# A change to a kernel

A Trainium2 kernel in raw Bass. Each change is traced through the code before it is run; then its result is given, and at the end why.

## The inputs

The reference program's inputs, by name, type and shape:

~~~text
x: float32 [32, 56, 128]
ctx_768: float32 [32, 1500, 96]
g_xattn: float32 [4]
g_ffn: float32 [4]
L0_xattn_Wq: float32 [128, 128]
L0_xattn_bq: float32 [128]
L0_xattn_Wk: float32 [96, 128]
L0_xattn_bk: float32 [128]
L0_xattn_Wv: float32 [96, 128]
L0_xattn_bv: float32 [128]
L0_xattn_Wo: float32 [128, 128]
L0_xattn_bo: float32 [128]
L0_xattn_ln_gamma: float32 [128]
L0_xattn_ln_beta: float32 [128]
L0_ffn_gate_w: float32 [128, 64]
L0_ffn_gate_b: float32 [64]
L0_ffn_w1: float32 [64, 128, 512]
L0_ffn_b1: float32 [64, 512]
L0_ffn_w2: float32 [64, 512, 128]
L0_ffn_b2: float32 [64, 128]
L1_xattn_Wq: float32 [128, 1024]
L1_xattn_Wk: float32 [96, 1024]
L1_xattn_Wv: float32 [96, 1024]
L1_xattn_Wo: float32 [1024, 128]
L1_xattn_bo: float32 [128]
L1_ffn_router_w: float32 [128, 16]
L1_ffn_wg_r: float32 [16, 128, 32]
L1_ffn_wu_r: float32 [16, 128, 32]
L1_ffn_wd_r: float32 [16, 32, 128]
L1_ffn_wg_s: float32 [2, 128, 64]
L1_ffn_wu_s: float32 [2, 128, 64]
L1_ffn_wd_s: float32 [2, 64, 128]
L2_xattn_W_d2v: float32 [128, 96]
L2_xattn_b_d2v: float32 [128]
L2_xattn_W_img: float32 [128, 128]
L2_xattn_b_img: float32 [128]
L2_xattn_W_txt: float32 [128, 128]
L2_xattn_b_txt: float32 [128]
L2_xattn_W_att0: float32 [64, 128]
L2_xattn_b_att0: float32 [64]
L2_xattn_W_att1: float32 [64, 128]
L2_xattn_b_att1: float32 [64]
L2_xattn_W_f1: float32 [512, 256]
L2_xattn_b_f1: float32 [512]
L2_xattn_W_f2: float32 [128, 512]
L2_xattn_b_f2: float32 [128]
L2_ffn_gate_w: float32 [128, 8]
L2_ffn_sw_gate: float32 [128, 128]
L2_ffn_sw_up: float32 [128, 128]
L2_ffn_sw_down: float32 [128, 128]
L2_ffn_ew_gate: float32 [8, 128, 128]
L2_ffn_ew_up: float32 [8, 128, 128]
L2_ffn_ew_down: float32 [8, 128, 128]
L3_xattn_Wq: float32 [128, 128]
L3_xattn_bq: float32 [128]
L3_xattn_Wk: float32 [96, 128]
L3_xattn_bk: float32 [128]
L3_xattn_Wv: float32 [96, 128]
L3_xattn_bv: float32 [128]
L3_xattn_Wo: float32 [128, 128]
L3_xattn_bo: float32 [128]
L3_ffn_w1: float32 [512, 128]
L3_ffn_b1: float32 [512]
L3_ffn_w2: float32 [128, 512]
L3_ffn_b2: float32 [128]
~~~

## The kernel

This version passes the check below. Parts that the changes do not touch are left out, as marked.

~~~python
from contextlib import ExitStack
import numpy as np
import concourse.bass as bass
from concourse import mybir
F32 = mybir.dt.float32
F32R = mybir.dt.float32r
BF16 = mybir.dt.bfloat16
I16 = mybir.dt.int16
I32 = mybir.dt.int32
U32 = mybir.dt.uint32
ALU = mybir.AluOpType
ACT = mybir.ActivationFunctionType
AX = mybir.AxisListType
B, NQ, D = 32, 56, 128
NK, DC = 1500, 96
T = B * NQ
CH = 448
NCH = T // CH
TT = 112
NT = T // TT
H = 16
HQ = H * NQ
# ... lines 23 to 25 left out
KT, KP = 12, 125
KA = DC + 1
# ... lines 28 to 31 left out
class Signal:
    def __init__(self, nc, name):
        self.sem = nc.alloc_semaphore(name)
        self.base = 0
    def at(self, n):
        return self.base + n
class Core:
    def __init__(self, nc, ctx, d, out):
        self.nc, self.ctx, self.d, self.out = nc, ctx, d, out
        self.ps = ctx.enter_context(nc.psum_tensor("ps", [128, 8, 512], F32))
# ... lines 42 to 55 left out
    def sig(self, name):
        s = Signal(self.nc, f"{name}_{self.part}")
        self.signals.append(s)
        return s
    def new_signals(self, later=False):
        nc, old = self.nc, self.signals
        if later:
            self.done += old
        elif old:
            with nc.Block() as block:
                @block.gpsimd
                def _(pool):
                    nc.clear_and_free_semaphores([s.sem for s in old])
# ... lines 69 to 76 stand in the diff
        self.squared = self.sig("squared")
        self.var_ready = self.sig("var_ready")
        self.std_ready = self.sig("std_ready")
        self.inverse_ready = self.sig("inverse_ready")
        self.inverse_spread = self.sig("inverse_spread")
    def linker(self, eng, which):
        s = self.step[which]
        def link(ins):
            ins.then_inc(s.sem, 1)
            s.base += 1
            eng.wait_ge(s.sem, s.base)
# ... lines 88 to 92 left out
def v(core, name, p=128):
    n = VECS.index(name)
    return core.vec[0:p, n:n + 1]
def start_up(core):
    nc, d = core.nc, core.d
    loaded, g_in = core.sig("loaded"), core.sb("g_in", [128, 8])
    consts, zeroed = core.sig("consts"), core.sig("zeroed")
    with nc.Block() as block:
# ... lines 101 to 116 left out
        def _(pool):
            nc.gpsimd.memset(core.ident[:, :], 0.0).then_inc(zeroed.sem, 1)
            pool.wait_ge(zeroed.sem, 1)
            nc.gpsimd.affine_select(out=core.ident[:, :], in_=core.ident[:, :], compare_op=ALU.not_equal,
                                    fill=1.0, base=0, pattern=[[-1, 128]],
# ... lines 122 to 124 left out
            for j in range(2):
                nc.gpsimd.affine_select(out=core.sum_row[:, j, :].rearrange("p (g c) -> p g c", c=32),
                                        in_=core.sum_row[:, j, :].rearrange("p (g c) -> p g c", c=32),
                                        compare_op=ALU.not_equal, fill=1.0, base=-((DH + 1) * j + DH),
                                        pattern=[[-32, 4], [0, 32]],
                                        channel_multiplier=1).then_inc(consts.sem, 1)
def layer_norm(core, src, dst, tag, finish=None, loads=None, gated=None, aside=None, fills=None, room=None):
    nc, ps = core.nc, core.ps
# ... lines 133 to 136 left out
    done, core.done = core.done, []
    with ExitStack() as ctx:
# ... lines 139 to 144 left out
        with nc.Block() as block:
            if loads:
                @block.sync
                def _(sp):
                    loads(sp)
# ... lines 150 to 157 left out
            def _(pe):
                for c in range(NCH):
                    if gated:
                        pe.wait_ge(added.sem, added.at(c + 1))
                    nc.tensor.matmul(ps[:, c, 0:CH], core.J[:, :], src[:, columns(c)],
                                     start=True, stop=True).then_inc(mean.sem, 1)
                for c in range(NCH):
# ... lines 165 to 170 left out
                for c in range(NCH):
# ... lines 172 to 179 left out
            def _(act):
# ... lines 181 to 183 left out
                for c in range(NCH):
# ... lines 185 to 187 left out
                nc.scalar.activation(sd[:, :], ps[0:TT, 4, 0:NT], ACT.Sqrt, bias=core.eps[0:TT, :]).then_inc(std.sem, 1)
            @block.vector
            def _(dve):
# ... lines 191 to 198 left out
                for c in range(NCH):
# ... lines 200 to 206 left out
                dve.wait_ge(cen.sem, cen.at(NCH))
# ... lines 208 to 219 left out
def context_statistics(core, rk, amax, csum):
    nc, d = core.nc, core.d
    with ExitStack() as ctx:
# ... lines 223 to 225 left out
        half = core.sb("cs_half", [KP, 2, KT, D // 2], F32, ctx)
# ... lines 227 to 233 left out
        with nc.Block() as block:
# ... lines 235 to 245 left out
            def _(pool):
                nc.gpsimd.memset(ct[DC:KA, :, :], 1.0).then_inc(ones_row.sem, 1)
                pool.sem_inc(halved.sem, 2)
# ... lines 249 to 255 left out
            def _(pe):
                pe.sem_inc(projected.sem, CS)
# ... lines 258 to 269 left out
            def _(act):
                act.sem_inc(squared.sem, 2)
                act.sem_inc(summed.sem, CS)
                act.wait_ge(ones_row.sem, 1)
                with act.Fori(0, B // CS) as i:
                    for s in range(CS):
                        act.wait_ge(ct_in[s].sem, 16 * i + 16)
                        act.wait_ge(summed.sem, CS * i + s + CS)
                        nc.scalar.activation(junk[:, :], ct[:, s, :], ACT.Copy,
                                             accum_out=csum[:, bass.ds(CS * i + s, 1)]).then_inc(summed.sem, 1)
# ... lines 280 to 287 left out
            def _(dve):
                link = core.linker(dve, "dve")
                dve.sem_inc(reduced.sem, 2)
                dve.sem_inc(maxed.sem, CS)
# ... lines 292 to 305 left out
def l2_norm_queries(core, qp, qn):
    nc, d = core.nc, core.d
    w_in = core.sig("l2q_w_in")
    mm1, qpd, sqd, mm2, nrm, inverted, spread = (core.sig(f"l2q_{n}") for n in (
        "mm", "qp", "sq", "sum", "norm", "inverted", "spread"))
    with ExitStack() as ctx:
# ... lines 312 to 316 left out
        with nc.Block() as block:
# ... lines 318 to 321 left out
            def _(pe):
                pe.wait_ge(w_in.sem, 16)
                for c in range(NCH):
                    nc.tensor.matmul(core.ps[:, c, 0:CH], wq[:, :], core.xn[:, c * CH:(c + 1) * CH],
                                     start=True, stop=True).then_inc(mm1.sem, 1)
                for c in range(NCH):
# ... lines 328 to 333 left out
                for c in range(NCH):
# ... lines 335 to 340 left out
            def _(act):
                for c in range(NCH):
                    s = slice(c * CH, (c + 1) * CH)
                    act.wait_ge(qpd.sem, c + 1)
                    nc.scalar.activation(x2[:, s], qp[:, s], ACT.Square).then_inc(sqd.sem, 1)
# ... lines 346 to 348 left out
            def _(dve):
                link = core.linker(dve, "dve")
                for c in range(NCH):
                    dve.wait_ge(mm1.sem, c + 1)
                    nc.vector.tensor_scalar(qp[:, c * CH:(c + 1) * CH], core.ps[:, c, 0:CH],
                                            v(core, "L0_bq"), None, ALU.add).then_inc(qpd.sem, 1)
                dve.wait_ge(qpd.sem, NCH)
# ... lines 356 to 358 left out
                for c in range(NCH):
                    s = slice(c * CH, (c + 1) * CH)
                    dve.wait_ge(spread.sem, c + 1)
                    link(nc.vector.tensor_tensor(qn[:, s], qp[:, s], core.ps[:, c, 0:CH], ALU.mult))
HB = B // 2
NP = HB // 2
QV = H // 4 * NQ
def fold_weights(core, L, M, N, cq, scale, keep_max, dh, values, norm=None):
    nc, d, ps = core.nc, core.d, core.ps
    with ExitStack() as c2:
        w_in, m_mm, m_sb = (core.sig(f"{L}_{n}") for n in ("w_in", "fold_mm", "fold_sb"))
        loads = []
        if N is not None:
            wva = core.sb(f"{L}_wva", [dh, H, KA], F32, c2)
            wo = core.sb(f"{L}_wo", [dh, H, D], F32, c2)
            loads += [(wva[:, :, :], "WvA"), (wo[:, :, :], "Wo")]
        if keep_max:
            wqt = core.sb(f"{L}_wqt", [dh, H, D], F32, c2)
            wka = core.sb(f"{L}_wka", [dh, H, KA], F32, c2)
            bqh = core.sb(f"{L}_bqh", [dh, H], F32, c2)
            loads += [(wqt[:, :, :], "WqT"), (wka[:, :, :], "WkAT"), (bqh[:, :], "bqh")]
        else:
            loads += [(M[:, :, :], "WkBD")]
        if values:
            loads += [(values[0][:, :], "WvE"), (values[1][:, :, :], "WoE")]
        nw = 16 * len(loads)
        def load(sp):
            for dst, name in loads:
# ... lines 387 to 390 left out
        with nc.Block() as block:
            if not norm:
                block.sync(load)
            if N is None and not keep_max:
                return
            @block.tensor
            def _(pe):
                pe.wait_ge(w_in.sem, nw)
                for h in range(H):
                    g, k = h // 4, h % 4
                    mm = nc.tensor.matmul(ps[0:KA, 4 + g, k * D:(k + 1) * D], wva[:, h, :], wo[:, h, :],
                                          start=True, stop=True)
                    if keep_max:
                        mm = nc.tensor.matmul(ps[:, g, k * KA:(k + 1) * KA], wqt[:, h, :], wka[:, h, :],
                                              start=True, stop=True)
                mm.then_inc(m_mm.sem, 1)
                if keep_max:
                    pe.wait_ge(m_sb.sem, 4)
                    for h in range(H):
                        mm = nc.tensor.matmul(ps[0:KA, 0, h:h + 1], wka[:, h, :], bqh[:, h:h + 1],
# ... lines 411 to 413 left out
            def _(dve):
                dve.wait_ge(m_mm.sem, 1)
                if keep_max:
                    for g in range(4):
                        nc.vector.tensor_copy(M[:, 4 * g:4 * g + 4, :].rearrange("p h n -> p (h n)"),
                                              ps[:, g, 0:4 * KA]).then_inc(m_sb.sem, 1)
                for g in range(4):
                    nc.vector.tensor_copy(N[:, 4 * g:4 * g + 4, :].rearrange("p h n -> p (h n)"),
                                          ps[0:KA, 4 + g, :]).then_inc(m_sb.sem, 1)
                if keep_max:
# ... lines 424 to 476 stand in the diff
PAIRS = H // 2
def in_parts(link, nc, parts, rest, src):
    for n, part in enumerate(parts):
        link(nc.vector.tensor_copy(part, src))
        if n < 2:
            link(nc.vector.tensor_tensor(rest, src, part, ALU.subtract))
            src = rest
# ... lines 484 to 489 left out
def attention_normed(core, L, qn, bo, rk, bit, image):
    nc, d, ps = core.nc, core.d, core.ps
    S = {n: core.sig(f"{L}_{n}").sem for n in NORMED_SIGNALS}
    KEYS_AT, VALUES_AT, IMAGE_AT_ = (0, 2, 6), (1, 3, 5, 7), (4, 8, 10)
    PICK_AT, SPREAD_AT, PROJECT_AT = 9, 9, 11
    with ExitStack() as ctx:
# ... lines 496 to 503 left out
        CT = [sb(f"ct{s}", [KA, NK]) for s in range(3)]
        turn, WK, WVE, WOE = sb("turn", [D, D]), sb("wk", [KA, D]), sb("wve", [KA, D]), sb("woe", [128, 4, D])
# ... lines 506 to 521 left out
        def queries(b):
            return QS[b.r % 6][:, 0:HQ].rearrange("p (m j q) -> p m j q", j=2, q=NQ)
# ... lines 524 to 535 left out
        with nc.Block() as block:
            @block.sync
            def _(sp):
                def place_keys(b, part):
                    made = (S["keys_first"], S["keys_second"], S["keys_third"])[part]
                    sp.wait_ge(made, b.lin(3, 3))
# ... lines 542 to 545 left out
                def store_image(b, c):
                    sp.wait_ge(S["img_seen"], b.lin(3, c + 1))
                    sp.dma_start(image.first[b.r:b.r + 1, :, columns(c)]
# ... lines 549 to 580 left out
            def _(pool):
                for t in CT:
                    nc.gpsimd.memset(t[DC:KA, :], 1.0).then_inc(S["ones_row"], 1)
# ... lines 584 to 592 left out
                def place_queries(b):
                    if b.r >= 6:
                        pool.wait_ge(S["scored"], b.lin(12, -60))
                    for u, (_, part) in enumerate(PRODUCTS):
                        for j in range(2):
                            r0 = u + NPROD * DH * j
                            pool.dma_start(queries(b)[r0:r0 + NPROD * DH:NPROD, :, j, :],
# ... lines 600 to 754 left out
            def _(act):
# ... lines 756 to 765 left out
                def copy_sums(b):
# ... lines 767 to 769 left out
                    nc.scalar.activation(UE[:, b.r % 4, :], ps[:, 4, 0:QV], ACT.Copy).then_inc(S["u_copied"], 1)
                def widen(b):
# ... lines 772 to 774 left out
                    for n in range(2):
                        nc.scalar.activation(wide[:, n, :].rearrange("p (c g d) -> p c g d", c=2, g=4),
                                             RC[:, 2 * n:2 * n + 2, :].unsqueeze(3).to_broadcast([2 * NQ, 2, 4, 32]),
                                             ACT.Copy).then_inc(S["sums_widened"], 1)
# ... lines 779 to 805 left out
            def _(dve):
# ... lines 807 to 812 left out
                def copy_values(b, g):
# ... lines 814 to 816 left out
                    nc.vector.tensor_copy(by_head(VS[b.r % 2])[:, 3 * H * g:3 * H * (g + 1), 0:DH],
# ... lines 818 to 831 left out
                def see_image(b, c):
# ... lines 833 to 837 left out
                    nc.vector.tensor_reduce(image.most[:, g:g + 1], image_bank(c), AX.X, ALU.max)
                    nc.vector.tensor_reduce(image.least[:, g:g + 1], image_bank(c), AX.X, ALU.min
# ... lines 840 to 853 left out
                def add_out(b):
                    dve.wait_ge(S["projected"], pair(b) + 1)
                    o = core.OT[:, b.lin(NQ, 0):b.lin(NQ, 2 * NQ)]
                    nc.vector.scalar_tensor_tensor(out=o, in0=ps[:, 5, 0:2 * NQ], scalar=bo, in1=o,
# ... lines 858 to 898 left out
                def chunks(t):
                    return t.rearrange("p (c n) -> p c n", c=NCH)
                in_parts(link, nc, [chunks(t[:, :]) for t in qparts],
                         chunks(P[:, :, :].rearrange("p s n -> p (s n)")), ps[:, 0:NCH, 0:CH])
                dve.wait_ge(S["q_zeroed"], 6)
                dve.sem_inc(S["q_split"], 1)
# ... lines 905 to 918 left out
QT = HQ // 128
CG = (3 * QT + 1) // 2
WIDE = {"raw_in0": 16 * NP, "raw_in1": 16 * NP, "hi_in0": 16 * NP, "hi_in1": 16 * NP,
        "keys_split0": 3 * NP, "keys_split1": 3 * NP, "rows_in0": 16 * NP, "rows_in1": 16 * NP,
        "qb_ready0": NP, "qb_ready1": NP, "ctr_in0": 16 * NP, "ctr_in1": 16 * NP,
        "chunk_scored": 2 * CG * NP, "chunk_maxed": 2 * CG * NP, "max_ready": 2 * NP,
        "max_negated": 2 * NP, "max_in0": 16 * NP, "max_in1": 16 * NP,
        "scored": 24 * NP, "exped": 24 * NP + 2, "weighed": 24 * NP + 2, "u_copied": 2 * NP + 1,
# ... lines 927 to 934 stand in the diff
    M = core.sb(f"{L}_M", [D, H, KA], F32, outer)
    cq = core.sb(f"{L}_cq", [KA, H], F32, outer)
    S = {n: core.sig(f"{L}_{n}") for n in [*WIDE, "ones_set"]}
    with outer:
        fold_weights(core, L, M, N, cq, scale, True, 64, None, norm)
# ... lines 940 to 953 stand in the diff
    CR = [sb(f"cr{s}", [DC, NK], F32R) for s in range(2)]
    QH = [sb(f"qh{s}", [KA, HQ], F32R) for s in range(2)]
    QL = [sb(f"ql{s}", [DC, HQ], F32R) for s in range(2)]
    CH = [sb(f"ch{s}", [KA, NK], F32R) for s in range(2)]
    CL = [sb(f"cl{s}", [DC, NK], F32R) for s in range(2)]
    CN = [sb(f"cn{s}", [KP, KT, KA]) for s in range(2)]
    P = sb("p", [KP, 2, HQ])
    RAW = [sb(f"raw{s}", [DC, NK]) for s in range(2)]
    UE = sb("ue", [KA, HQ])
    UN = sb("un", [DC, H, 2, NQ])
    mp = sb("mp", [128, 3 * QT])
    mu = sb("mu", [128, QT])
    mc = sb("mc", [128, HB, QT])
    dn, dr = (qp[DC:DC + 8, n, 0:TT] for n in range(2))
# ... lines 968 to 974 left out
    U = ps[0:KA, 4:6, 0:HALF]
# ... lines 976 to 981 left out
    def batch(ap, i, s):
        return ap[bass.ds(2 * i + s + b0, 1), :, :].rearrange("o p n -> (o p) n")
    def negated(i, s):
        return mc[:, bass.ds(2 * i + s, 1), :].rearrange("p o n -> p (o n)")
    def folded(i, s):
        return qp[0:DC, bass.ds(2 * i + s, 1), :].rearrange("p o n -> p (o n)")
    def image_part(t, i, c):
        return t[bass.ds(2 * i + (c // 3 + b0), 1), :, c % 3 * 500:(c % 3 + 1) * 500].rearrange("o p n -> (o p) n")
    def image_column(t, i, c):
        return t[:, bass.ds(6 * i + (c + 3 * b0), 1)]
    def groups_by(k):
        return k // KT * CG + min(k % KT + 1, CG)
    def pairs(eng, body, last=1):
        body(0, False, True, True)
        with eng.Fori(1, NP - last) as i:
# ... lines 997 to 1011 left out
    def loads(sp):
        for s in range(2):
            raw_keys(sp, 0, s)
            rows(sp, 0, s)
    def rounded_loads(pool):
        for s in range(2):
            first_pass_keys(pool, 0, s)
        for s in range(2):
# ... lines 1020 to 1029 stand in the diff
                sp.wait_ge(*at("den_inverted", 2 * i + s + 1))
                sp.dma_start(den.rearrange("o (t n) -> (o t) n", t=8), dr).then_inc(S["den_stored"].sem, 16)
                sp.wait_ge(*at("den_stored", 32 * i + 16 * s + 16))
                sp.dma_start(RB[:, :], den.to_broadcast([DC, HQ])).then_inc(S["den_in"].sem, 16)
            def body(i, prev, nxt, after):
                if prev:
                    invert(i - 1, 1)
# ... lines 1037 to 1047 left out
        def _(pool):
# ... lines 1049 to 1065 left out
            def max_row(i, s):
                pool.wait_ge(*at("max_negated", 2 * i + s + 1))
                pool.dma_start(QH[s][DC:KA, :], negated(i, s)).then_inc(S[f"max_in{s}"].sem, 16)
            def norm(i, s):
                pool.wait_ge(*at("den_in", 32 * i + 16 * s + 16))
                nc.gpsimd.tensor_tensor(UN[:, :, s, :], heads(UE[0:DC, :]), heads(RB[:, :]), ALU.mult
                                        ).then_inc(S["u_normed"].sem, 1)
            for s in range(2):
                first_pass_inputs(0, s, False)
            for s in range(2):
# ... lines 1076 to 1083 stand in the diff
                    if s == 0 and prev:
                        norm(i - 1, 1)
                    if s == 1:
                        norm(i, 0)
                    if nxt:
                        pool.wait_ge(*at("scored", 24 * i + 12 * s + 12))
                        split_keys(i + 1, s)
                    if after:
                        pool.wait_ge(*at("chunk_scored", 2 * CG * i + 3 * CG + CG * s))
# ... lines 1093 to 1098 left out
        def _(pe):
            def chunks(i, s, k, ahead=False):
# ... lines 1101 to 1103 left out
                if not ahead:
                    pe.wait_ge(*at("chunk_maxed", 2 * CG * i + CG * s + k))
                elif CG * s + k >= 2:
                    pe.wait_ge(*at("chunk_maxed", CG * s + k - 1))
                bank = 0 if ahead and (CG * s + k) % 2 == 1 else 6
                for a in range(2 if k < CG - 1 else 1):
                    t, c = (2 * k + a) // 3, (2 * k + a) % 3
                    mm = nc.tensor.matmul(ps[:, bank + a, 0:500], QB[s][:, t * 128:(t + 1) * 128],
                                          CR[s][:, c * 500:(c + 1) * 500], start=True, stop=True)
                mm.then_inc(S["chunk_scored"].sem, 1)
            def project(i):
                pe.wait_ge(*at("u_normed", 2 * i + 3))
                for h in range(H):
                    mm = nc.tensor.matmul(ps[:, 6, 0:2 * NQ], N[0:DC, h, :],
                                          UN[:, h, :, :].rearrange("p s q -> p (s q)"),
                                          start=(h == 0), stop=(h == H - 1))
# ... lines 1120 to 1144 left out
            def make_image(i, k, nxt):
# ... lines 1146 to 1149 left out
                if nxt:
                    pe.wait_ge(*at("chunk_maxed", 2 * CG * i + 2 * CG + groups_by(k)))
                else:
                    pe.wait_ge(*at("chunk_maxed", 2 * CG * i + 2 * CG))
# ... lines 1154 to 1156 left out
            def aside(i, k, prev, nxt):
                if k == 10 and prev:
                    if nxt:
                        pe.wait_ge(*at("chunk_maxed", 2 * CG * i + 2 * CG + groups_by(k)))
                    project(i - 1)
            def body(i, prev, nxt, after):
                for k in range(24):
                    if nxt:
# ... lines 1165 to 1168 left out
                        if k % KT < CG:
                            chunks(i + 1, k // KT, k % KT)
                    if k % KT:
                        weigh(i, k)
                        aside(i, k, prev, nxt)
                        make_image(i, k, nxt)
                    if k + 2 < 24:
                        score(i, k + 2)
                    elif nxt:
                        score(i + 1, k - 22)
# ... lines 1179 to 1190 stand in the diff
            project(NP - 1)
        @block.scalar
        def _(act):
            act.sem_inc(S["exped"].sem, 2)
            act.sem_inc(S["u_copied"].sem, 1)
            def out(i):
                act.wait_ge(*at("projected", i + 1))
                nc.scalar.activation(core.OT[:, bass.ds((2 * i + b0) * NQ, 2 * NQ)], ps[:, 6, 0:2 * NQ],
                                     ACT.Identity, bias=bo).then_inc(S["out_copied"].sem, 1)
            def copy_sums(i, s):
                act.wait_ge(*at("weighed", 24 * i + 12 * s + 14))
                act.wait_ge(*at("u_normed", 2 * i + s + 1))
                nc.scalar.activation(two(UE[:, :]), U, ACT.Copy).then_inc(S["u_copied"].sem, 1)
            def load_image(i, c):
                act.dma_start(IX[:, :], image_part(image.first, i, c)).then_inc(S["img_in"].sem, 16)
            def value(i, c, again=True):
# ... lines 1207 to 1209 left out
                nc.scalar.activation(IY[:, :], IX[:, :], ACT.Identity, scale=bit.out[:, jin:jin + 1],
                                     bias=v(core, "d2v")).then_inc(S["img_valued"].sem, 1)
            def keep_image(i, c, again):
# ... lines 1213 to 1216 left out
                nc.scalar.activation(IO[c % 2][:, :], ps[:, 7, 0:500], ACT.Copy,
                                     accum_out=image_column(image.sums, i, c)).then_inc(S["img_kept"].sem, 1)
            def store_image(i, c):
                act.wait_ge(*at("img_kept", 6 * i + c + 1))
                act.dma_start(image_part(image.second, i, c), IO[c % 2][:, :]
                              ).then_inc(S[f"img_out{c % 2}"].sem, 16)
            def image_step(i, n, prev, nxt):
                for c, k in enumerate(IMAGE_AT):
                    if n == k + 2:
                        keep_image(i, c, prev or c >= 2)
                    if n == k + 3:
                        store_image(i, c)
                        if c < 5 or nxt:
                            value(i, c + 1) if c < 5 else value(i + 1, 0)
                    if n == k + 4 and (c < 4 or nxt):
# ... lines 1232 to 1241 stand in the diff
                    if n == 12 and prev:
                        out(i - 1)
                    if n == 1 and prev:
                        copy_sums(i - 1, 1)
                    if n == 13:
                        copy_sums(i, 0)
                    act.wait_ge(*at("scored", 24 * i + n + 1))
# ... lines 1249 to 1257 left out
        def _(dve):
            dve.sem_inc(S["weighed"].sem, 2)
            dve.sem_inc(S["u_normed"].sem, 1)
            def chunk_max(i, s, k, ahead=False):
                bank = 0 if ahead and (CG * s + k) % 2 == 1 else 6
                n = 2 if k < CG - 1 else 1
                dve.wait_ge(*at("chunk_scored", 2 * CG * i + CG * s + k + 1))
                nc.vector.tensor_reduce(mp[:, 2 * k:2 * k + n], ps[:, bank:bank + n, 0:500],
                                        AX.X, ALU.max).then_inc(S["chunk_maxed"].sem, 1)
                if k < CG - 1:
                    return
                dve.wait_ge(*at("chunk_maxed", 2 * CG * i + CG * s + CG))
# ... lines 1270 to 1286 left out
            def see_image(i, c):
                dve.wait_ge(*at("img_kept", 6 * i + c + 1))
                nc.vector.tensor_reduce(image_column(image.most, i, c), IO[c % 2][:, :], AX.X, ALU.max)
                nc.vector.tensor_reduce(image_column(image.least, i, c), IO[c % 2][:, :], AX.X, ALU.min
                                        ).then_inc(S["img_seen"].sem, 1)
            def body(i, prev, nxt, after):
                for k in range(24):
                    if nxt and k % KT < CG:
# ... lines 1295 to 1306 left out
            for s in range(2):
                for k in range(CG):
# ... lines 1309 to 1312 left out
    for name, n in WIDE.items():
        S[name].base += n
def by_head(values):
    return values[:, :, :, :].rearrange("p t m (j e) -> p (t m j) e", j=2)
class Batch:
# ... lines 1318 to 1324 left out
    def there(self):
        return self.turn is not None or 0 <= self.r < B
    def lin(self, a, c):
        if self.turn is None:
# ... lines 1329 to 1341 left out
def attention_clipped(core, L, src, bo, scale, clip, csum, norm):
    nc, d, ps = core.nc, core.d, core.ps
    S = {n: core.sig(f"{L}_{n}").sem for n in CLIP_SIGNALS}
    with ExitStack() as ctx:
        clipped_pass(core, L, S, src, bo, scale, clip, csum, ctx, norm)
def clipped_pass(core, L, S, src, bo, scale, clip, csum, ctx, norm):
    nc, d, ps = core.nc, core.d, core.ps
# ... lines 1349 to 1354 left out
    WQ, WK, WVE, WOE = sb("wq", [D, D]), sb("wk", [KA, D]), sb("wve", [KA, D]), sb("woe", [128, 4, D])
    CK, CV = sb("ck", [KA, NK]), sb("cv", [KA, NK])
# ... lines 1357 to 1366 left out
    b0, b1 = sb("b0", [TT, 8], BF16), sb("b1", [TT, 8], BF16)
# ... lines 1368 to 1375 left out
    def queries(b):
        return QS[b.r % 4][:, 0:HQ].rearrange("p (m j q) -> p m j q", j=2, q=NQ)
# ... lines 1378 to 1445 left out
    def loads(sp):
        for dst, name in ((WQ[:, :], "WqP"), (WK[:, :], "WkP"), (WVE[:, :], "WvE"), (WOE[:, :, :], "WoE"),
                          (WO[:, :], "WoN")):
            sp.dma_start(dst, d[f"{L}_{name}"]).then_inc(S["w_in"], 16)
        load_keys(sp, first)
        load_values(sp, first)
        sp.wait_ge(S["w_in"], 80)
        sp.wait_ge(S["ck_in"], 16)
        sp.wait_ge(S["cv_in"], 16)
    def fills(pool):
        for t in (CK, CV):
            nc.gpsimd.memset(t[DC:KA, :], 1.0).then_inc(S["ones_row"], 1)
# ... lines 1458 to 1471 left out
    with nc.Block() as block:
# ... lines 1473 to 1594 left out
        def _(pe):
# ... lines 1596 to 1708 left out
            def make_queries(c):
                nc.tensor.matmul(ps[:, c, 0:CH], WQ[:, :], src[:, c * CH:(c + 1) * CH], start=True, stop=True
                                 ).then_inc(S["q_made"], 1)
# ... lines 1712 to 1759 left out
        def _(act):
            def copy_values(b, g):
                act.wait_ge(S["values_made"], b.lin(4, g + 1))
                nc.scalar.activation(by_head(VS[b.r % 2])[:, 3 * H * g:3 * H * (g + 1), 0:DH],
                                     ps[0:KP, 5, 0:3 * D].rearrange("p (h c) -> p h c", c=DH),
                                     ACT.Copy).then_inc(S["values_copied"], 1)
            def copy_keys(b, c):
# ... lines 1767 to 1773 left out
                nc.scalar.activation(Kf[:, columns(c)], key_bank(b, c), ACT.Copy).then_inc(S["keys_copied"], 1)
# ... lines 1775 to 1784 left out
            def copy_turned(b):
                act.wait_ge(S["turned"], b.lin(1, 1))
                nc.scalar.activation(LBT[:, :], ps[0:8, 5, 128:128 + TT], ACT.Copy)
                nc.scalar.activation(MT[:, :], ps[0:24, 5, 0:TT], ACT.Copy).then_inc(S["turn_copied"], 1)
            def copy_sums(b):
# ... lines 1790 to 1792 left out
                nc.scalar.activation(UE[:, b.r % 2, :], ps[:, 4, 0:QV], ACT.Copy).then_inc(S["u_copied"], 1)
            def widen(b):
# ... lines 1795 to 1798 left out
                for n in range(2):
                    nc.scalar.activation(wide(n).rearrange("p (c g d) -> p c g d", c=2, g=4),
                                         RC[:, 2 * n:2 * n + 2, :].unsqueeze(3).to_broadcast([2 * NQ, 2, 4, 32]),
                                         ACT.Copy).then_inc(S["sums_widened"], 1)
# ... lines 1803 to 1808 left out
            def out(b):
                act.wait_ge(S["projected"], half_of(b, 1))
                nc.scalar.activation(core.OT[:, bass.ds(b.lin(NQ, 0), 2 * NQ)], ps[:, 5, 0:2 * NQ],
                                     ACT.Identity, bias=bo).then_inc(S["out_copied"], 1)
# ... lines 1813 to 1864 left out
        def _(dve):
# ... lines 1866 to 1871 left out
            def split_queries(c):
# ... lines 1873 to 1875 left out
                dve.sem_inc(S["q_split"], 1)
# ... lines 1877 to 1978 left out
def experts0(core, gate):
    nc, d, ps = core.nc, core.d, core.ps
    R = E0 * CAP
    TT, NT, HT = 128, T // 128, T // 256
# ... lines 1983 to 1985 left out
    with ExitStack() as ctx:
# ... lines 1987 to 1996 left out
        def load_weights(eng, e2, s):
            for src, dst in ((d["L0_w1"], w1), (d["L0_w2"], w2)):
                eng.dma_start(dst[:, s, :, :], src[e2, :, :, :]).then_inc(wt_in[s].sem, 16)
            eng.dma_start(b2[:, s, :], d["L0_b2"][e2, :, :]).then_inc(wt_in[s].sem, 16)
        with ExitStack() as c1:
# ... lines 2002 to 2006 left out
            at = sb("at", [TT, NT, 8], U32, c=c1)
# ... lines 2008 to 2015 left out
            S = {n: core.sig(f"moe_{n}").sem for n in names}
# ... lines 2017 to 2021 left out
            with nc.Block() as block:
# ... lines 2023 to 2054 left out
                def _(act):
                    act.wait_ge(S["turned"], NT)
                    nc.scalar.activation(xnn[:, :, :].rearrange("p t n -> p (t n)"),
                                         ps[0:TT, 2:6, :].rearrange("p b n -> p (b n)")[:, 0:T],
                                         ACT.Copy).then_inc(S["rows_copied"], 1)
# ... lines 2060 to 2063 left out
                def _(pool):
# ... lines 2065 to 2069 left out
                    nc.gpsimd.affine_select(out=tri[:, :], in_=tri[:, :], compare_op=ALU.is_gt, fill=0.0,
                                            base=0, pattern=[[1, TT]],
# ... lines 2072 to 2083 left out
                def _(dve):
# ... lines 2085 to 2088 left out
                    for b in range(2):
# ... lines 2090 to 2094 left out
                        for t in range(HT * b, HT * b + HT):
                            ins = nc.vector.max(top[:, t, :], V[:, t, :])
                        link(ins)
                        for t in range(HT * b, HT * b + HT):
                            ins = nc.vector.max_index(at[:, t, :], top[:, t, :], V[:, t, :])
                        link(ins)
                    link(nc.vector.tensor_copy(idx[:, :, :], at[:, :, :]))
                    for k in range(TOPK0):
                        ins = nc.vector.tensor_tensor(hot[k][:, :, :], im[:, :].unsqueeze(1).to_broadcast([TT, NT, E0]),
# ... lines 2104 to 2133 left out
        with ExitStack() as c2:
# ... lines 2135 to 2142 left out
            S = {n: core.sig(f"moe_{n}").sem for n in names}
# ... lines 2144 to 2273 left out
        with ExitStack() as c3:
# ... lines 2275 to 2277 left out
            S = {n: core.sig(f"moe_{n}").sem for n in [f"gathered{g}" for g in range(len(groups))]
                 + ["gates_act", "gates_dve", "mix_turned"]}
            with nc.Block() as block:
# ... lines 2281 to 2290 left out
                def _(act):
                    for t in range(NT):
                        nc.scalar.activation(by_gate[0][:, t, :], core.ident[:, :], ACT.Copy,
                                             scale=gat[0][:, t:t + 1]).then_inc(S["gates_act"], 1)
# ... lines 2295 to 2317 left out
def gated_experts(core, L, tag, n_exp, n_chunk, eps, gate, gated):
    nc, d, ps = core.nc, core.d, core.ps
    EA = n_exp + 1
    E3 = 3 * EA
    with ExitStack() as ctx:
# ... lines 2323 to 2337 left out
        S = {n: core.sig(f"{L}f_{n}").sem for n in names}
# ... lines 2339 to 2341 left out
        def loads(sp):
            sp.dma_start(wr[:, :], d[f"{L}_wr"]).then_inc(S["wr_in"], 16)
            sp.dma_start(ex32[:, :, :], d[f"{L}_ex"]).then_inc(S["ex_in"], 16)
            sp.dma_start(wg[:, :, :], d[f"{L}_wg"]).then_inc(S["wg_in"], 16)
            sp.dma_start(wu[:, :, :], d[f"{L}_wu"]).then_inc(S["wu_in"], 16)
            sp.dma_start(wd[:, :, :], d[f"{L}_wd"]).then_inc(S["wd_in"], 16)
        layer_norm(core, core.xT, core.xn, tag, loads=loads, gated=gated)
# ... lines 2349 to 2407 left out
        feed_forward(core, S, n_chunk, (wg, wu, wd), (sg, t1, hh), gate, ex=ex, combT=combT)
def feed_forward(core, S, n_chunk, weights, bufs, gate, ex=None, combT=None, b1=None, b2=None):
    nc, ps = core.nc, core.ps
    wg, wu, wd = weights
    sg, t1, hh = bufs
    with nc.Block() as block:
# ... lines 2414 to 2445 left out
        def _(act):
            if wu is None:
                act.sem_inc(S["hidden"], 2)
            with act.Fori(0, NCH) as i:
                for c in range(n_chunk):
                    s = c % 2
                    act.wait_ge(S["lifted"], n_of(i, c) + 1)
                    if wu is None:
                        act.wait_ge(S["lowered"], free(i, c))
                        nc.scalar.activation(hh[:, s, :], ps[:, 3 * s, 0:CH], ACT.Gelu,
                                             bias=b1[c]).then_inc(S["hidden"], 1)
# ... lines 2457 to 2460 left out
        def _(dve):
            dve.sem_inc(S["lowered"], 2)
            dve.sem_inc(S["added"], 1)
            if wu is not None:
                dve.sem_inc(S["hidden"], 2)
# ... lines 2466 to 2486 left out
def binarized_mlp(core, gate, gated):
    nc, d, ps = core.nc, core.d, core.ps
    with ExitStack() as ctx:
# ... lines 2490 to 2496 left out
        S = {n: core.sig(f"bin_{n}").sem for n in ("w_in", "signed", "binarized", "turned", "lifted",
# ... lines 2498 to 2548 left out
        self.core, self.q = core, {}
# ... lines 2550 to 2563 left out
def quantize_weights(core, bit, names, norm=None):
    nc, d, ps = core.nc, core.d, core.ps
# ... lines 2566 to 2613 left out
    nc, ps = core.nc, core.ps
# ... lines 2615 to 2661 left out
def bit_attend(core, bit, VI, FU, image):
    nc, d, ps = core.nc, core.d, core.ps
    order = attend_order()
    NJ, place = len(order), {t: j for j, t in enumerate(order)}
    AHEAD = 4
    with ExitStack() as ctx:
        V = VI[:, :].bitcast(BF16)
# ... lines 2669 to 2682 left out
        add = core.sb("bat_add", [D, 2 * NQ], F32, ctx)
        sm = core.sb("bat_sm", [128, 2, 4], F32, ctx)
        S = {n: core.sig(f"bat_{n}").sem for n in
# ... lines 2686 to 2692 left out
        with nc.Block() as block:
# ... lines 2694 to 2701 left out
            def _(pe):
                def query(j):
# ... lines 2704 to 2708 left out
                    if a == 1:
                        pe.wait_ge(S["fused"], place[0, i] + 1)
# ... lines 2711 to 2817 left out
            def _(act):
                def copy_query(j):
# ... lines 2820 to 2822 left out
                    nc.scalar.activation(QW[:, :, :].rearrange("p s q -> p (s q)"), ps[:, 7, 0:2 * NQ],
                                         ACT.Copy).then_inc(S["q_copied"], 1)
                def copy_values(b, lo, hi, bank):
                    k = b // 2
                    act.wait_ge(S["v_turned"], 2 * b + (1 if lo == 0 else 2))
                    if k >= 4:
                        act.wait_ge(S["weighed"], place[1, k - 4] + 1)
                    nc.scalar.activation(VT[k % 4][:, b % 2, lo:hi, :].rearrange("p t n -> p (t n)"),
                                         ps[0:KP, bank, :].bitcast(BF16)[:, 0:(hi - lo) * 128],
                                         ACT.Copy).then_inc(S["vt_copied"], 1)
# ... lines 2833 to 2840 left out
                def copy_out(j):
                    act.wait_ge(S["o_turned"], j + 1)
                    nc.scalar.activation(OT[:, :, :].rearrange("p s q -> p (s q)"), ps[:, 7, 0:128],
                                         ACT.Copy).then_inc(S["ot_copied"], 1)
                def make_add(j):
# ... lines 2846 to 2849 left out
                    nc.scalar.activation(add[:, :], ps[:, 7, 0:2 * NQ], ACT.Identity, scale=cs[:, a, 2:3],
                                         bias=cs[:, a, 3:4]).then_inc(S["add_made"], 1)
                def value(b):
# ... lines 2853 to 2855 left out
                    nc.scalar.activation(Y[:, :], VI[:, b * NK:(b + 1) * NK], ACT.Identity,
                                         scale=bit.out[:, jimg:jimg + 1], bias=v(core, "img")
# ... lines 2858 to 2982 left out
def quantized(core, bit, link, dst, src, k, tmp, p=128):
# ... lines 2984 to 2986 left out
def bit_linear(core, bit, name, q, dst, relu, tag):
    nc, ps = core.nc, core.ps
    p, kt, outs = BITS[name]
    j = bit.weight(name)
    S = {n: core.sig(f"{tag}_{n}").sem for n in ("made", "copied")}
    no = outs // 128
    with nc.Block() as block:
        @block.tensor
        def _(pe):
            for o in range(no):
                for c in range(NCH):
# ... lines 2998 to 3003 left out
                    mm.then_inc(S["made"], 1)
        @block.scalar
        def _(act):
            for o in range(no):
                bias = v(core, name if no == 1 else f"{name}_{o}")
                for c in range(NCH):
                    n = o * NCH + c
                    act.wait_ge(S["made"], n + 1)
                    nc.scalar.activation(dst[:, o, c * CH:(c + 1) * CH], ps[:, n % 8, 0:CH],
                                         ACT.Relu if relu else ACT.Identity, scale=bit.out[:, j:j + 1],
                                         bias=bias).then_inc(S["copied"], 1)
def bit_attention(core, bit, image, norm):
    nc, ps = core.nc, core.ps
    with ExitStack() as ctx:
# ... lines 3018 to 3023 left out
        with ExitStack() as c1:
            V = core.sb("bit_V", [128, B * NK], I16, c1)
# ... lines 3026 to 3071 left out
def build(nc, d, out):
    with ExitStack() as ctx:
        core = Core(nc, ctx, d, out)
# ... lines 3075 to 3080 left out
        bit, image = Bit(core, ctx), Image(core)
# ... lines 3082 to 3129 left out
    ctx = f["ctx_768"]
# ... lines 3131 to 3147 left out
    for L, dh in (("L0", 8), ("L1", 64), ("L3", 8)):
# ... lines 3149 to 3227 left out
~~~

## The check

Each version is built for the chip and then run in the instruction-level simulator with its race detector on. The run must end, and the outputs must be finite and agree with the reference within bounds. A version can fail by a data race, a semaphore race, a deadlock, NaN or inf, wrong values, a read of memory that it has not written, or a refusal by the build. The simulator fills memory that was never written with NaN and refuses most reads of bytes that still belong to an earlier tile.

## Change 1, to the kernel above

~~~diff
--- before.py
+++ after.py
@@ -69,8 +69,6 @@
         self.signals = []
         self.part += 1
         self.step = {e: self.sig(f"{e}_step") for e in ("dve", "act", "pe", "pool")}
-        self.queries_made, self.queries_act, self.queries_dve = (
-            self.sig(f"queries_{n}") for n in ("made", "act", "dve"))
         self.gate_added = self.sig("gate_added")
         self.mean_ready = self.sig("mean_ready")
         self.centred = self.sig("centred")
@@ -424,53 +422,33 @@
                     dve.wait_ge(m_mm.sem, 2)
                     nc.vector.tensor_scalar(cq[:, :], ps[0:KA, 0, 0:H], scale, None,
                                             ALU.mult).then_inc(m_sb.sem, 1)
-def make_queries(core, qp, M, cq, src, scale, half, loads, rounded_loads):
+def first_queries(core, S, qp, M, cq, src, scale, half, rounded_loads):
     nc, ps = core.nc, core.ps
-    qmm, qa, qd_ = core.queries_made, core.queries_act, core.queries_dve
-    nch = NCH // 2
+    b0 = half * HB
+    def at(name, n):
+        return S[name].sem, S[name].at(n)
+    def bank(h):
+        return ps[0:DC, h // 4, h % 4 * 2 * NQ:(h % 4 + 1) * 2 * NQ].rearrange("p (b q) -> p b q", q=NQ)
+    def place(h):
+        return qp[0:DC, 0:2, h * NQ:(h + 1) * NQ]
     with nc.Block() as block:
-        block.sync(loads)
         block.gpsimd(rounded_loads)
         @block.tensor
         def _(pe):
-            with pe.Fori(0, nch) as c:
-                for h in range(H):
-                    w = qa if h % 2 == 0 else qd_
-                    pe.wait_ge(w.sem, w.at(8 * c + h // 2 + 1))
-                    nc.tensor.matmul(ps[0:KA, h % 8, 0:CH], M[:, h, :],
-                                     src[:, bass.ds(c * CH + half * nch * CH, CH)],
-                                     start=True, stop=True).then_inc(qmm.sem, 1)
-        def bank(h):
-            return ps[0:KA, h % 8, 0:CH].rearrange("p (b q) -> p b q", q=NQ)
-        def place(h, c):
-            return qp[0:KA, bass.ds(c * 8, 8), h * NQ:(h + 1) * NQ]
+            for h in range(H):
+                nc.tensor.matmul(ps[0:DC, h // 4, h % 4 * 2 * NQ:(h % 4 + 1) * 2 * NQ], M[:, h, 0:DC],
+                                 src[:, b0 * NQ:(b0 + 2) * NQ], start=True, stop=True
+                                 ).then_inc(S["early_made"].sem, 1)
         @block.scalar
         def _(act):
-            act.sem_inc(qa.sem, 4)
-            with act.Fori(0, nch) as c:
-                for h in range(0, H, 2):
-                    act.wait_ge(qmm.sem, qmm.at(H * c + h + 1))
-                    if cq is not None:
-                        ins = nc.scalar.activation(place(h, c), bank(h), ACT.Identity,
-                                                   bias=cq[:, h:h + 1], scale=scale)
-                    else:
-                        ins = nc.scalar.activation(place(h, c), bank(h), ACT.Copy)
-                    ins.then_inc(qa.sem, 1)
+            for h in range(0, H, 2):
+                act.wait_ge(*at("early_made", h + 1))
+                nc.scalar.activation(place(h), bank(h), ACT.Identity, bias=cq[0:DC, h:h + 1], scale=scale)
         @block.vector
         def _(dve):
-            dve.sem_inc(qd_.sem, 4)
-            with dve.Fori(0, nch) as c:
-                for h in range(1, H, 2):
-                    dve.wait_ge(qmm.sem, qmm.at(H * c + h + 1))
-                    if cq is not None:
-                        ins = nc.vector.tensor_scalar(place(h, c), bank(h), scale, cq[:, h:h + 1],
-                                                      ALU.mult, ALU.add)
-                    else:
-                        ins = nc.vector.tensor_copy(place(h, c), bank(h))
-                    ins.then_inc(qd_.sem, 1)
-    qmm.base += H * nch
-    qa.base += H * nch // 2 + 4
-    qd_.base += H * nch // 2 + 4
+            for h in range(1, H, 2):
+                dve.wait_ge(*at("early_made", h + 1))
+                nc.vector.tensor_scalar(place(h), bank(h), scale, cq[0:DC, h:h + 1], ALU.mult, ALU.add)
 PRODUCTS = [(0, 0), (0, 1), (1, 0), (1, 1), (0, 2), (2, 0)]
 NPROD = len(PRODUCTS)
 PF = 2 * DH
@@ -927,8 +905,10 @@
         "den_out": 32 * NP, "den_stored": 32 * NP, "den_in": 32 * NP, "den_inverted": 2 * NP,
         "u_normed": 2 * NP + 1, "projected": NP, "out_copied": NP,
         "img_in": 96 * NP, "img_valued": 6 * NP, "img_scaled": 6 * NP, "img_rounded": 6 * NP,
+        "early_made": H, "late_made": 2 * H, "late_copied": 2 * H,
         "img_made": 6 * NP, "img_kept": 6 * NP, "img_seen": 6 * NP, "img_out0": 48 * NP, "img_out1": 48 * NP}
 IMAGE_AT = (1, 4, 7, 13, 16, 19)
+LATE_BATCHES = (HB - 2) // 2
 def attention_wide(core, L, src, bo, scale, bit, image, norm):
     outer = ExitStack()
     N = core.sb(f"{L}_N", [KA, H, D], F32, outer)
@@ -940,14 +920,15 @@
         for half in range(2):
             with ExitStack() as ctx:
                 qp = core.sb(f"{L}_qp{half}", [DC + 8, HB, HQ], F32, ctx)
-                def queries(loads, rounded_loads):
-                    make_queries(core, qp, M, cq, src, scale, half, loads, rounded_loads)
-                attend_wide(core, f"{L}{half}", S, qp, N, bo, half, ctx, bit, image, queries)
-def attend_wide(core, tag, S, qp, N, bo, half, ctx, bit, image, queries):
+                attend_wide(core, f"{L}{half}", S, qp, (M, cq, src, scale), N, bo, half, ctx, bit, image)
+def attend_wide(core, tag, S, qp, query, N, bo, half, ctx, bit, image):
     nc, d, ps = core.nc, core.d, core.ps
     b0 = half * HB
+    M, cq, src, scale = query
     def at(name, n):
         return S[name].sem, S[name].at(n)
+    def late_batches(e):
+        return 2 + LATE_BATCHES * (e // H)
     def sb(name, shape, dt=F32):
         return core.sb(f"{tag}_{name}", shape, dt, ctx)
     QB = [sb(f"qb{s}", [DC, HQ], F32R) for s in range(2)]
@@ -1020,10 +1001,12 @@
             high_keys(pool, 0, s)
         for s in range(2):
             nc.gpsimd.tensor_copy(CH[s][DC:KA, :], core.ones[DC:KA, 0:1].to_broadcast([1, NK])).then_inc(S["ones_set"].sem, 1)
-    queries(loads, rounded_loads)
+    first_queries(core, S, qp, M, cq, src, scale, half, rounded_loads)
     with nc.Block() as block:
         @block.sync
         def _(sp):
+            sp.wait_ge(*at("ctr_in1", 16))
+            loads(sp)
             def invert(i, s):
                 sp.wait_ge(*at("u_copied", 2 * i + s + 2))
                 sp.dma_start(dn, UE[DC:KA, :]).then_inc(S["den_out"].sem, 16)
@@ -1076,8 +1059,10 @@
                 split_keys(0, s, False)
             for s in range(2):
                 pool.wait_ge(*at("chunk_scored", CG * s + CG))
+                pool.wait_ge(*at("late_copied", H))
                 first_pass_inputs(1, s)
             max_row(0, 0)
+            pool.wait_ge(*at("late_copied", 2 * H))
             def body(i, prev, nxt, after):
                 max_row(i, 1)
                 for s in range(2):
@@ -1179,12 +1164,22 @@
                     if k % KT == 0:
                         aside(i, k, prev, nxt)
                         weigh(i, k)
+            def late_query(e):
+                if e >= 4:
+                    pe.wait_ge(*at("late_copied", e - 3))
+                c = (b0 + late_batches(e)) * NQ
+                nc.tensor.matmul(ps[0:DC, 2 + e % 4, 0:LATE_BATCHES * NQ], M[:, e % H, 0:DC], src[:, c:c + LATE_BATCHES * NQ],
+                                 start=True, stop=True).then_inc(S["late_made"].sem, 1)
             pe.wait_ge(S["ones_set"].sem, 2 * half + 2)
             for s in range(2):
                 for k in range(CG):
                     chunks(0, s, k, True)
+                    late_query(CG * s + k)
+            for e in range(2 * CG, 2 * H):
+                late_query(e)
             pe.wait_ge(*at("chunk_maxed", 2 * CG))
             score(0, 0)
+            pe.wait_ge(*at("late_copied", 2 * H))
             score(0, 1)
             pairs(pe, body)
             pe.wait_ge(*at("u_normed", 2 * NP))
@@ -1232,10 +1227,19 @@
                         j = (i, c + 2) if c < 4 else (i + 1, c - 4)
                         act.wait_ge(*at("img_valued", 6 * i + c + 2))
                         load_image(*j)
+            def copy_late_query(e):
+                act.wait_ge(*at("late_made", e + 1))
+                n, h = late_batches(e), e % H
+                nc.scalar.activation(qp[0:DC, n:n + LATE_BATCHES, h * NQ:(h + 1) * NQ],
+                                     ps[0:DC, 2 + e % 4, 0:LATE_BATCHES * NQ].rearrange("p (b q) -> p b q", q=NQ),
+                                     ACT.Identity, bias=cq[0:DC, h:h + 1], scale=scale
+                                     ).then_inc(S["late_copied"].sem, 1)
             load_image(0, 0)
             value(0, 0, False)
             act.wait_ge(*at("img_valued", 1))
             load_image(0, 1)
+            for e in range(2 * H):
+                copy_late_query(e)
             def body(i, prev, nxt, after):
                 for n in range(24):
                     image_step(i, n, prev, nxt)
~~~

### Trace

1. Hunks in order.
 - The `queries_made/act/dve` signals go.
 - `make_queries` becomes `first_queries`: 16 matmuls into PSUM banks 0 to 3, copied by ACT (even h) and DVE (odd h) into `qp[0:DC, 0:2]`, counted on `early_made`.
 - `WIDE` gains `early_made` 16, `late_made` 32 and `late_copied` 32. `LATE_BATCHES` is (16-2)//2 = 7.
 - `attend_wide` receives `(M, cq, src, scale)`.
 - SP now runs `loads` in the main block after `ctr_in1` reaches 16.
 - Pool gains waits on `late_copied` for H and 2*H.
 - PE gains `late_query`, banks 2 to 5.
 - ACT gains 32 `copy_late_query` calls.

2. Removed signals. Their only printed users stood in `make_queries`, also removed. `loads` leaves the preparatory block and keeps one caller, on SP. The closure `queries(loads, rounded_loads)` is replaced at its single call. No printed wait is left behind.

3. Shapes. HB = 16, NP = 8, HQ = 896, QT = 7, CG = 11. In `first_queries` a head has 2*56 = 112 columns. Four heads take 448 of the 512 columns of one bank, so no matmul crosses a bank. `M[:, h, 0:DC]` gives 96 output partitions. `place(h)` is [96, 2, 56], and `bank(h)` is the same after rearranging. A late matmul has 7*56 = 392 columns. `late_batches(0)` = 2 and `late_batches(16)` = 9, covering batches 2..8 and 9..15. With the first two batches, all 16 are written.

4. Is row 96 of `qp` still wanted? The old copy wrote `qp[0:KA]`, the new one `qp[0:DC]`. The printed reader `folded` takes `qp[0:DC, ...]`, and `dn, dr` take `qp[DC:DC + 8, n, 0:TT]`, filled by DMA before use. A bias constant along the keys cancels in the softmax. Nothing printed reads the missing row.

5. PE ordering in `first_queries`. PE runs `for h in range(H)` with no wait at all. Each matmul increments `early_made`. ACT at h = 0 waits for `early_made >= 1`, and then reads `ps[0:DC, 0, 0:112]`. DVE at h = 1 waits for 2, and reads `ps[0:DC, 0, 112:224]`.
 - h = 0 writes bank 0, columns 0:112; count 1; ACT starts its read.
 - h = 1 writes bank 0, columns 112:224, with nothing making PE wait for ACT.
 - h = 2 writes columns 224:336 and h = 3 writes 336:448, all in bank 0.
 Do the bytes overlap? No: each head owns its columns, so no value is overwritten. `start=True` clears only written-bits, and no group here accumulates, so values would be right.

6. Are those accesses legal by bank? The Trainium skill's PSUM page says that two different engines may not access one bank in one 32-partition quadrant at once, even at disjoint columns, reads against reads included. Here all operands cover partitions 0..95, three common quadrants. PE's matmul for h = 1 against ACT's read of h = 0 is bank 0 on both sides. The only edge is matmul 0 to ACT read 0, and none goes from that read to matmul 1. ACT's h = 0 read and DVE's h = 1 read are also the same bank, with no edge between them.

7. Could timing or another wait close it? A middle trip: h = 8..11 all sit in bank 2. ACT's read at h = 8 needs 9 increments, while PE issues h = 9, 10 and 11 behind 8 at once. The last trip: h = 12 in bank 3 is read by ACT at count 13, h = 13 by DVE at count 14, while PE writes h = 14 and 15. Only h = 15 is free of later writes, and even that DVE read can overlap ACT's h = 14 read. The removed code used `h % 8` as a whole bank per head and waited on `qa`/`qd_` before refilling it, so it had no such sharing. Nothing in the new block orders the pairs.

8. Copies of the first two batches carry no increment. `fold_weights` likewise hands `M` across a block boundary without a wait on its last `m_sb`. How the block boundary finishes the engines is not printed, so it adds only slight doubt.

9. Late queries, banks. `late_query(e)` uses bank 2 + e % 4, that is 2..5. The ahead chunks use bank 0 (odd index) or 6 (even index), two banks wide, hence 0, 1, 6, 7. No sharing. For e = 4 PE waits `late_copied` 1, the copy of e = 0 from bank 2; for e = 31 it waits 28, the copy of e = 27. The one reader, ACT, waits `late_made` e + 1. One bank per head, closed correctly.

10. Entry to scoring. `score(0, 0)` follows `chunk_maxed` 2*CG but precedes the full late wait; `score(0, 1)` follows `late_copied` 2*H. The body of `score` is left out, so its banks are not claimed; the placement fits the first score slot lying outside 2..5.

11. Deadlock question. Pool first does the inputs of both slots for pair 0, then `split_keys`, and only then waits `chunk_scored` 11 and `late_copied` 16. The sixteenth copy needs e = 15, which follows chunk 15 (s = 1, k = 4) on PE; QB[1] is asked for before Pool's wait. ACT starts its copies after one image load and value step. SP's `loads` needs only `ctr_in1`, whose fills are first-pass ones. No cycle appears in the printed lines.

12. Reads of late data. `first_pass_inputs(1, s)` takes batches 2 and 3, written by e = 0..15, and waits `late_copied` H. Later pairs come after the 2*H wait. Counts per half are 16, 32 and 32, matching the `WIDE` additions, so bases for half 1 are right.

13. Weighing. The late path holds up by its rotation and waits. The early path packs four heads in each bank while PE, ACT and DVE run on it with only forward edges. It is the first new block executed, and the missing edges are missing on every schedule. The numerical result would be right, so the forecast is a report of a PSUM bank conflict in `first_queries`, bank 0, between PE's write of head 1 and ACT's read of head 0. The residual doubt is whether the checker counts disjoint columns.

Verdict before the run: it fails with a data race (chance of passing: 22 in 100).

### Result

The version failed with a data race.

~~~text
PsumBankConflict: PSUM bank conflict (core 0): Activation READ(ps) and the earlier PE WRITE(ps) both use PSUM bank 0, partitions 0-31, and nothing orders them: the earlier instruction is PE instruction #8091 and engine Activation is only synchronized with PE instructions through #8088.
Prior Instruction I-16405 :  PE Matmult out=[dt.float32@ps_set+336:[[4096, 96], [1, 112]]] in=[dt.float32@xn_set:[[1792, 128], [1, 112]], dt.float32@L1_M_set+291:[[1552, 128], [1, 96]]] start_tensor_calc=True stop_tensor_calc=True tile_size=(128, 128) tile_position=(0, 0)  update:S[L1_early_made_5]++1
Current Instruction I-16421 : ACT Activation wait:S[L1_early_made_5]>=1 out=[dt.float32@L1_qp0_set:[[14336, 96], [896, 2], [1, 56]]] in=[dt.float32@ps_set:[[4096, 96], [1, 112]], dt.float32@L1_cq_set:[[16, 96], [1, 1]], 0.125, 0] func=ActivationFunctionType.Identity 
~~~

## Trying a fix

Steps 5 to 7 found it: ACT's head 0 read waits `early_made` 1, yet PE's offset 336 write, head 3, shares bank 0. A repair needs complete banks before reads and one reader per bank; splitting heads 0..7 and 8..15 supplies both.

~~~diff
--- before.py
+++ after.py
@@ -442,11 +442,11 @@
         @block.scalar
         def _(act):
-            for h in range(0, H, 2):
-                act.wait_ge(*at("early_made", h + 1))
+            for h in range(H // 2):
+                act.wait_ge(*at("early_made", h // 4 * 4 + 4))
                 nc.scalar.activation(place(h), bank(h), ACT.Identity, bias=cq[0:DC, h:h + 1], scale=scale)
         @block.vector
         def _(dve):
-            for h in range(1, H, 2):
-                dve.wait_ge(*at("early_made", h + 1))
+            for h in range(H // 2, H):
+                dve.wait_ge(*at("early_made", h // 4 * 4 + 4))
                 nc.vector.tensor_scalar(place(h), bank(h), scale, cq[0:DC, h:h + 1], ALU.mult, ALU.add)
 PRODUCTS = [(0, 0), (0, 1), (1, 0), (1, 1), (0, 2), (2, 0)]
~~~

ACT reads banks 0 and 1 after counts 4 and 8; DVE reads banks 2 and 3 after 12 and 16. PE never returns to a bank being read, and the readers share none. All 16 heads are still copied, with the same total and no new space. The remaining risk is a fault hidden until now in the late queries, the moved `loads`, or their left-out partners. The printed waits there look closed, so a pass is likelier. Chance of passing: 77 in 100.

The patched version passed the check.

The patched version passed in the simulator and was not run on a chip. It cures the fault: every read follows the last write to its bank, and ACT and DVE no longer share one. DVE's first copy now waits for twelve matmuls. Another place to mend is the layout in the matmul output and `bank(h)`, with a bank per head and guarded reuse. So the try's "A repair needs complete banks before reads and one reader per bank" is too strict: a wait of the later write for the earlier read, or an order between the two readers, would also do. The pass also bears out the forecast's reading of the late queries.

## Why change 1 failed

Two engines on one PSUM bank and 32-partition quadrant need an order, even at disjoint columns; the Trainium skill's PSUM page says so. In the earlier passing kernel each head took a whole bank, `h % 8`, and `w.at(8 * c + h // 2 + 1)` guarded its reuse. A chip would be harmed if the accesses overlap: the page gives status 1004 and mostly wrong data for colliding reads.

The trace in hindsight. The forecast before the run was right. Steps 5 and 6 decided it. Step 13 names "PE's write of head 1"; that pair is unordered too, but the message names head 3.

Step 8 misleads in "hands `M` across a block boundary without a wait on its last `m_sb`": the first four increments are the four copies into M, and PE has `pe.wait_ge(m_sb.sem, 4)`. The last printed increment belongs to `cq`, and no printed line waits for that one. Step 4 is false in saying that `dn` and `dr` are both filled by DMA: the printed DMA fills `dn` only, and `dr` is the source of the DMA that follows the wait on `den_inverted`. Step 11 is false in "after one image load and value step": ACT also issues `load_image(0, 1)` before its first `copy_late_query`.

The result settles the doubt in step 13: the checker counts disjoint columns. Step 10 and the QB[1] remark in step 11 rest on left-out lines.

To carry over. When a change packs several matmul outputs into one PSUM bank, check that every two accesses by different engines to the same bank and quadrant are ordered one way or the other, even at disjoint columns. Either the reader waits for the write or the later write waits for the read, and two reading engines need an order as well.
